# A change to a kernel

A Trainium2 kernel in raw Bass. Each change is traced through the code before it is run; then its result is given, and at the end why.

## The inputs

From the reference program:

~~~python
kernel_name = 'mk_seq_postln_d1_jaxref_r4_1978d0'
~~~

The reference program's inputs, by name, type and shape:

~~~text
L0_attn_x: float32 [4, 1024, 256]
L0_attn_Wq: float32 [256, 256]
L0_attn_Wk: float32 [256, 256]
L0_attn_Wv: float32 [256, 256]
L0_attn_Wfc: float32 [256, 256]
L0_ffn_router_weight: float32 [32, 256]
L0_ffn_router_bias: float32 [32]
L0_ffn_gate_w: float32 [32, 128, 256]
L0_ffn_up_w: float32 [32, 128, 256]
L0_ffn_down_w: float32 [32, 256, 128]
L0_ffn_shared_gate_w: float32 [256, 256]
L0_ffn_shared_up_w: float32 [256, 256]
L0_ffn_shared_down_w: float32 [256, 256]
~~~

## The kernel

This version passes the check below. Parts that the changes do not touch are left out, as marked.

~~~python
from contextlib import ExitStack
import concourse.bass as bass
from concourse import mybir
F32 = mybir.dt.float32
BF16 = mybir.dt.bfloat16
U32 = mybir.dt.uint32
I32 = mybir.dt.int32
ALU = mybir.AluOpType
ACT = mybir.ActivationFunctionType
AX = mybir.AxisListType.X
P = 128
NTOK, DM = 4096, 256
NT = NTOK // P
KC = DM // P
NH = 16
HD = DM // NH
NE, EI = 32, 128
TOPK, NGROUP = 4, 4
# ... lines 19 to 22 left out
CT = 512
CH = NTOK // CT
TPC = CT // P
SLOT = 8
GRP = CT // SLOT
# ... lines 28 to 37 stand in the diff
COUNT_BANKS = (4, 4, 4, 7, 4, 4, 4, 5)
# ... lines 39 to 45 stand in the diff
MAXTILES = NTOK * TOPK // P + NE - 1
EBITS = 5
assert NE == 1 << EBITS
SLOTS = 2 * P
PADS = SLOTS + SLOTS // QUAD
REGION = NTOK + P
XROWS = NE * REGION + P + QUAD * P
PAD_PARTS = 4
assert CH == 8
NOWHERE = 1 << 18
assert MAXTILES + QUAD <= SLOTS
# ... lines 57 to 70 stand in the diff
    xs = nc.dram_tensor("expert_rows", [XROWS, ROW], F32).ap()
    z = nc.dram_tensor("pick_rows", [TOPK * NTOK, DM], F32).ap()
    q_slots = nc.dram_tensor("q_slots", [CH, SLOT, DM, GRP], F32).ap()
    k_slots = nc.dram_tensor("k_slots", [CH, SLOT, DM, GRP], F32).ap()
    v_slots = nc.dram_tensor("v_slots", [CH, SLOT, DM, GRP], F32).ap()
    o_slots = nc.dram_tensor("o_slots", [CH, SLOT, DM, GRP], F32).ap()
    with ExitStack() as ctx:
        def sb(name, shape, dt=F32):
            return ctx.enter_context(nc.sbuf_tensor(name, shape, dt))
        def bank(name):
            return ctx.enter_context(nc.psum_tensor(name, [P, 512], F32))
        def sem(name):
            return ctx.enter_context(nc.semaphore(name))
        def over(tensor, at, *shape):
            size = 1
            for n in shape:
                size *= n
            part = tensor[:, at:at + size]
            if len(shape) == 2:
                return part.rearrange("p (a b) -> p a b", a=shape[0])
            if len(shape) == 3:
                return part.rearrange("p (a b c) -> p a b c", a=shape[0], b=shape[1])
            return part
# ... lines 94 to 99 left out
        wgu_sb = sb("wgu_sb", [P, NE * KC * 2 * EI])
        wd_sb = sb("wd_sb", [P, NE * DM])
        prod = sb("prod", [P, 25 * DM])
        ident = sb("ident", [P, P])
        before_b = sb("before_b", [P, P], BF16)
        ones_b = sb("ones_b", [P, P], BF16)
        iota_e = sb("iota_e", [P, NE])
# ... lines 107 to 145 left out
        sx = sb("sx", [P, NT * DM])
        def x1_of(b):
            return over(sx, b * TPC * DM, TPC, DM)
        stage = sb("stage", [P, TPC, TOPK, ROW])
# ... lines 150 to 160 left out
        bidx = sb("bidx", [P, TPC, 8], U32)
        onehot = sb("onehot", [P, TPC, TOPK, NE], BF16)
        wsel = sb("wsel", [P, TPC, TOPK, NE])
        w4 = sb("w4", [P, TPC, TOPK])
# ... lines 165 to 167 left out
        idw = sb("idw", [P, TPC, TOPK, 2])
        ranks_sb = sb("ranks_sb", [P, TPC + 1, NE])
        rank = sb("rank", [P, TPC, TOPK])
        pos = [sb(f"pos{i}", [P, TPC, TOPK], U32) for i in range(2)]
        late = wsel.rearrange("p t k e -> p (t k e)")
        dstats = [over(late, g * TPC * 6, TPC, 6) for g in range(CH)]
        dmv = [over(late, 192 + g * TPC * 2, TPC, 2) for g in range(CH)]
# ... lines 175 to 181 stand in the diff
        whole = over(prod, 2 * VE, VE + NE)
        ends = over(prod, 3 * VE + NE, NE)
        first_row = over(prod, 3 * VE + 2 * NE, VE + NE)
        lens = over(prod, 4 * VE + 3 * NE, VE)
# ... lines 186 to 192 stand in the diff
        slot_u = sb("slot_u", [P, 2], U32)
        slot_m = sb("slot_m", [P, 2], U32)
        slot_first = sb("slot_first", [P, 2])
        slot_base = sb("slot_base", [P, 2])
        slot_row = sb("slot_row", [P, 4])
        tab = sb("tab", [1, PADS + 8], I32)
        pack = [sb(f"pack{i}", [1, SLOTS // QUAD]) for i in range(2)]
        packed = sb("packed", [1, SLOTS // QUAD], U32)
        before = sb("before", [1, SLOTS // QUAD], U32)
        quadf = sb("quadf", [P, 1], U32)
        ids_last = sb("ids_last", [P, 2], U32)
        ids = [sb(f"ids{i}", [P, 2], U32) for i in range(2)]
        meta = [sb(f"meta{i}", [P, 2, 2]) for i in range(2)]
        kept = [sb(f"kept{i}", [P, 2, 2]) for i in range(2)]
        xtT = [over(prod, i * 2 * DM, 2 * KC * P) for i in range(2)]
        y_sb = [over(prod, (4 + 2 * i) * DM, 2, DM) for i in range(2)]
        xt = [over(prod, 8 * DM + i * 2 * ROW, 2, ROW) for i in range(2)]
        y_last = over(prod, 8 * DM, 2, DM)
        cth = [over(prod, 8 * DM + 4 * ROW + i * 2 * P, 2 * P) for i in range(2)]
        hT = [over(prod, 8 * DM + 4 * ROW + (4 + 2 * i) * P, 2 * P) for i in range(2)]
# ... lines 213 to 222 stand in the diff
        q_wr k_wr v_wr o_wr q_rd k_rd v_rd o_rd
        proj_ready evac s_ready smax qk_shift exp_ready p_sum p_rec p_norm pT ptx_ready o_ready o_copied
        y_ready res_ready st mvs veps_ready rstd_ready nmean_ready x1_ready
        x1T_ps x1T_copied logits_ready eneg_ready gu_ready th_ready gth_ready hs_ready sd_ready sx_ready
        route onehot_ready idw_ready staged rank_ready rk pos_ready scat0 scat1 scat2 scat3
        b tabT tab_ready
        xt0 xt1 cX_ps cX_copied cmeta kept ws_ready ids_ready cgu_ps cth_ready ch_ready cy_ps cy_copied
        yscat0 yscat1
        e_free e_z e_half e_sum
        d_a d_ps dst_ready dmv_ready dveps_ready drstd_ready dnm_ready o2_ready stored""".split()
        S = {name: sem(name) for name in SEMS}
        xT_loaded = [S["xT_loaded0"], S["xT_loaded1"]]
        x_loaded = [S["x_loaded0"], S["x_loaded1"]]
# ... lines 236 to 246 stand in the diff
        def wait_apart(eng, semaphore, value):
            goal = value if isinstance(value, int) else eng.snap(eng.to_reg(value))
            eng.wait_ge(S["consts"], NCONST)
# ... lines 250 to 257 stand in the diff
            return (word // NE ** slot) % NE
        def slot_rows(dram, n):
            return dram[n].rearrange("t r g -> r t g")
        @block.sync
        def _(sp):
# ... lines 263 to 267 left out
            def load_x(n):
                if n >= 2:
                    sp.wait_ge(S["res_ready"], 2 * (n - 1))
                sp.dma_start(x_sb[n % 2][:, :, :],
                             x[n * CT:(n + 1) * CT, :].rearrange("(k p) c -> p k c", p=P))\
                    .then_inc(x_loaded[n % 2], 16)
            def write_slots(dram, tensor, n, done, landed):
                sp.wait_ge(S["evac"], 6 * n + done)
# ... lines 276 to 290 left out
            def read_q(n):
# ... lines 292 to 294 left out
                rows = q_slots[n].rearrange("t (d h) g -> (t d) (h g)", d=HD)
                for half in range(QB):
                    sp.dma_start(Q2[half * 64:(half + 1) * 64, half * 1024:(half + 1) * 1024],
                                 rows[half * 64:(half + 1) * 64, :]).then_inc(S["q_rd"], 16)
            def read_k(n, pairs):
# ... lines 300 to 302 left out
                rows = k_slots[n].rearrange("t (d h) g -> (t d) (h g)", d=HD)
                for pair in pairs:
                    for t in range(2 * pair, 2 * pair + 2):
                        sp.dma_start(K2[t * HD:(t + 1) * HD, (t % KB) * 1024:(t % KB + 1) * 1024],
                                     rows[t * HD:(t + 1) * HD, :]).then_inc(S["k_rd"], 16)
            def read_v(n):
# ... lines 309 to 311 left out
                rows = v_slots[n].rearrange("t (j d) g -> (t j) (d g)", d=HD)
                for c in range(KB):
                    sp.dma_start(V2[c * 32:(c + 1) * 32, c * 1024:(c + 1) * 1024],
                                 rows[c * 32:(c + 1) * 32, :]).then_inc(S["v_rd"], 16)
# ... lines 316 to 421 left out
            sp.wait_ge(S["q_wr"], 32 * CH)
            sp.wait_ge(S["k_wr"], 32 * CH)
            sp.wait_ge(S["v_wr"], 64 * CH)
            sp.dma_start(wd_sb[:, 0:WD_EARLY * DM], wd[:, 0:WD_EARLY * DM]).then_inc(S["big_w"], 16)
            sp.wait_ge(S["s_ready"], 2 * CH)
            width = GU_EARLY * KC * 2 * EI
            sp.dma_start(wgu_sb[:, 0:width], wgu[:, 0:width]).then_inc(S["big_w"], 16)
            write_o(7)
            read_o(7)
            sp.wait_ge(S["o_ready"], 2 * CH)
            sp.wait_ge(S["o_rd"], 32 * CH)
            half = (GU_EARLY + 10) * KC * 2 * EI
            sp.dma_start(wgu_sb[:, width:half], wgu[:, width:half]).then_inc(S["big_w"], 16)
            sp.dma_start(wgu_sb[:, half:], wgu[:, half:]).then_inc(S["big_w"], 16)
            sp.wait_ge(S["y_ready"], 2 * CH)
            sp.dma_start(wd_sb[:, WD_EARLY * DM:WD_LAST * DM], wd[:, WD_EARLY * DM:WD_LAST * DM])\
                .then_inc(S["big_w"], 16)
            for part in range(PAD_PARTS):
                n = NE // PAD_PARTS
                sp.dma_start(xs[0:NE * REGION, :].rearrange("(e r) c -> r e c", r=REGION)
                             [0:P, part * n:(part + 1) * n, :],
                             pad_rows[:, :].unsqueeze(1).broadcast_to([P, n, ROW])).then_inc(S["pads"], 16)
            sp.wait_ge(S["gu_ready"], 2 * (X1T + 1))
            sp.dma_start(wd_sb[:, WD_LAST * DM:NE * DM], wd[:, WD_LAST * DM:NE * DM]).then_inc(S["big_w"], 16)
            quads = n_quads(sp)
            for i in range(TPC):
                sp.wait_ge(scattered[i], 16 * TOPK * CH)
            sp.wait_ge(S["pads"], 16 * (QUAD + PAD_PARTS))
            def load_rows(pair, par, first):
                rows = [sp.value_load(tab[0:1, bass.ds(pair * QUAD + 2 * par + j, 1)], min_val=0, max_val=XROWS - P)
                        for j in range(2)]
                if not first:
                    sp.wait_ge(S["cX_ps"], 2 * pair + par - 1)
                    sp.wait_ge(S["cmeta"], 2 * pair + par - 1)
                for j in range(2):
                    sp.dma_start(xt[par][:, j, :], xs[bass.ds(rows[j], P), :]).then_inc(xt_loaded[par], 16)
            load_rows(0, 0, True)
            load_rows(0, 1, True)
# ... lines 460 to 477 stand in the diff
            pool.memset(Q2, 0.0).then_inc(S["zeros"], 1)
            pool.memset(ident[:, :], 1.0).then_inc(S["consts"], 1)
            pool.memset(before_b[:, :], 1.0).then_inc(S["consts"], 1)
            pool.memset(ones_b[:, :], 1.0).then_inc(S["consts"], 1)
            pool.memset(neg_half[:, :], -0.5).then_inc(S["consts"], 1)
            pool.memset(pad_rows[:, :], 0.0).then_inc(S["consts"], 1)
            pool.iota(iota_e[:, :], [[1, NE]], base=0, channel_multiplier=0,
# ... lines 485 to 487 left out
            pool.iota(outid[:, :, :], [[P * TOPK, TPC], [1, TOPK]], base=0, channel_multiplier=TOPK,
# ... lines 489 to 493 left out
            pool.affine_select(out=ident[:, :], in_=ident[:, :], compare_op=ALU.is_equal, fill=0.0,
# ... lines 495 to 499 left out
            pool.memset(ranks_sb[:, TPC, :], float(P)).then_inc(S["consts"], 1)
# ... lines 501 to 537 left out
            quads = n_quads(pool)
            def scatter_y(pair, par, index, rows):
                wait_apart(pool, S["ids_ready"], pair * 2 + par + 1)
                wait_apart(pool, S["cy_copied"], pair * 2 + par + 1)
                for j in range(2):
                    pool.indirect_dma_start(
                        z, bass.IndirectOffsetOnAxis(ap=index[:, j:j + 1], axis=0),
                        rows[:, j, :], None, bounds_check=TOPK * NTOK - 1,
                        oob_is_err=False).then_inc(y_scattered[par], 16)
            with pool.Fori(0, quads - 1) as quad:
                scatter_y(quad, 0, ids[0], y_sb[0])
                scatter_y(quad, 1, ids[1], y_sb[1])
            scatter_y(quads - 1, 0, ids[0], y_sb[0])
            scatter_y(quads - 1, 1, ids_last, y_last)
            def invert_sums(g, step, first, last):
                pool.wait_ge(S["dveps_ready"], step + 1)
                pool.tensor_tensor(drstd[g][:, first:last], dveps[g][:, first:last], neg_half[:, first:last],
                                   ALU.pow).then_inc(S["drstd_ready"], 1)
            for g in range(CH - 1):
# ... lines 557 to 575 stand in the diff
        def _(act):
            act.wait_ge(S["consts"], NCONST)
            for i in range(QUAD):
                act.dma_start(xs[NE * REGION + (i + 1) * P:NE * REGION + (i + 2) * P, :], pad_rows[:, :])\
# ... lines 580 to 584 left out
            def stage_rows(e, tiles):
                act.wait_ge(S["x1_ready"], TPC * (e + 1))
                act.wait_ge(S["idw_ready"], 2 * e + 2)
                for i in tiles:
                    if e:
                        act.wait_ge(scattered[i], 16 * TOPK * e)
                    act.activation(stage[:, i, :, 0:DM],
                                   x1_of(e)[:, i, :].unsqueeze(1).broadcast_to([P, TOPK, DM]), ACT.Copy)
                    act.activation(stage[:, i, :, ID:ID + 2], idw[:, i, :, :], ACT.Copy).then_inc(S["staged"], 1)
# ... lines 594 to 636 left out
            def tanh_of(b, f):
# ... lines 638 to 640 left out
                elif b >= 2:
                    act.wait_ge(S["proj_ready"], 6 * CH)
# ... lines 643 to 833 left out
            quads = n_quads(act)
# ... lines 835 to 839 left out
            def copy_y(n, par, old, final=False):
                act.wait_ge(S["cy_ps"], n + 1)
                act.wait_ge(S["kept"], n + 1)
                if old is not None:
                    act.wait_ge(y_scattered[par], old)
# ... lines 845 to 848 left out
                last.then_inc(S["cy_copied"], 1)
            def keep_meta(n, par):
                act.wait_ge(S["cmeta"], n + 1)
                if not (isinstance(n, int) and n < 2):
                    act.wait_ge(S["ids_ready"], n - 1)
                    act.wait_ge(S["cy_copied"], n - 1)
                act.activation(kept[par][:, :, :], meta[par][:, :, :], ACT.Copy).then_inc(S["kept"], 1)
            def pairs(quad, par, has_prev, has_next):
                n = quad * 2 + par
                keep_meta(n, par)
                if has_next:
                    copy_xT(n + 1, 1 - par)
                act.wait_ge(S["cgu_ps"], n + 1)
                act.activation(cth[par][:, :], banks[par][:, 0:2 * P], ACT.Silu)\
                    .then_inc(S["cth_ready"], 1)
# ... lines 864 to 886 stand in the diff
                act.wait_ge(S["o2_ready"], step + 1)
                at = g * CT
                act.dma_start(out[at + first * P:at + last * P, :].rearrange("(t p) c -> p t c", p=P),
                              x1_of(g)[:, first:last, :]).then_inc(S["stored"], 16)
            for g in range(CH - 1):
                finish(g, g, 0, TPC)
            finish(CH - 1, CH - 1, 0, 2)
            finish(CH - 1, CH, 2, TPC)
            act.wait_ge(S["stored"], 16 * (CH + 1))
        @block.tensor
        def _(pe):
# ... lines 898 to 1237 left out
            quads = n_quads(pe)
# ... lines 1239 to 1248 left out
            def pairs(quad, par, has_prev, has_next):
                n = quad * 2 + par
                if has_next:
                    transposes(n + 1, 1 - par, quad if par == 0 else quad + 1)
                pe.wait_ge(S["cX_copied"], n + 1)
                pe.wait_ge(S["ws_ready"], n + 1)
                if not (isinstance(n, int) and n < 2):
                    pe.wait_ge(S["ch_ready"], n - 1)
                for j in range(2):
                    for u in range(2):
                        for k in range(KC):
                            c = (j * KC + k) * P
                            w = (2 * k + u) * EI
                            last = mm(banks[par][:, (2 * u + j) * P:(2 * u + j + 1) * P],
                                      ws[par][:, j, w:w + EI], xtT[par][:, c:c + P], k, KC)
                last.then_inc(S["cgu_ps"], 1)
                if par == 0:
                    word[0] = quad_experts(pe, quad)
                if has_prev:
                    down(n - 1, 1 - par, 0 if par else QUAD)
            def down(n, par, slot):
                pe.wait_ge(S["ch_ready"], n + 1)
                if not (isinstance(n, int) and n < 2):
                    pe.wait_ge(S["cy_copied"], n - 1)
                for j in range(2):
                    last = mm(banks[6 + par][:, j * DM:(j + 1) * DM], hT[par][:, j * P:(j + 1) * P],
                              wd_sb[:, bass.ds(expert(word[0], slot + j) * DM, DM)], 0, 1)
                last.then_inc(S["cy_ps"], 1)
            transposes(0, 0, 0)
            quads_with_ends(pe, quads, pairs)
            down(quads * 2 - 1, 1, 2)
            def sum_down(g):
                pe.wait_ge(S["hs_ready"], 2 * (g + 1))
                for t in range(TPC):
                    for k in range(2):
                        pe.matmul(sum_of(g, t), hs_of(g)[:, k, t * P:(t + 1) * P], wsd_sb[:, k, :],
# ... lines 1285 to 1305 stand in the diff
            dve.memset(stage[:, :, :, WT + 1:ROW], 0.0).then_inc(S["cast"], 1)
            dve.wait_ge(S["bits"], 2)
            dve.tensor_scalar(lower[:, :], lower[:, :], 0.0, None, ALU.is_gt).then_inc(S["masks"], 1)
            dve.tensor_scalar(bit_u[:, :], part_u[:, :], 4, 1, ALU.logical_shift_right, ALU.bitwise_and)\
# ... lines 1310 to 1313 left out
            dve.tensor_scalar(t2_mask[:, 0:1], t2_mask[:, 1:2], -1.0, 1.0, ALU.mult, ALU.add).then_inc(S["masks"], 1)
# ... lines 1315 to 1318 left out
            def residual(b, pair):
# ... lines 1320 to 1323 left out
                dve.tensor_tensor(res[:, 2 * pair:2 * pair + 2, :], x_sb[b % 2][:, 2 * pair:2 * pair + 2, :],
                                  banks[OUT_BANKS[pair]][:, :].rearrange("p (i c) -> p i c", c=DM), ALU.add)\
                    .then_inc(S["res_ready"], 1)
            def moments_of(b):
# ... lines 1328 to 1335 left out
                dve.tensor_scalar(vepst[:, :], mvt[:, :, 1], EPS, None, ALU.add).then_inc(S["veps_ready"], 1)
            def negate_mean(b):
                dve.wait_ge(S["rstd_ready"], b + 1)
                dve.scalar_tensor_tensor(out=nmeant[:, :], in0=mvt[:, :, 0], scalar=-1.0, in1=rstdt[:, :],
                                         op0=ALU.mult, op1=ALU.mult).then_inc(S["nmean_ready"], 1)
# ... lines 1341 to 1346 left out
            def shift(p, hf):
                dve.wait_ge(S["s_ready"], 2 * p + hf + 1)
                dve.tensor_reduce(smax[:, hf, :], score_view(hf), AX, ALU.max).then_inc(S["smax"], 1)
                dve.wait_ge(S["smax"], 2 * p + hf + 1)
                dve.tensor_tensor(parts(soft, hf), score_view(hf), spread(smax, hf), ALU.subtract)\
                    .then_inc(S["qk_shift"], 1)
            def weights(p, hf):
                dve.wait_ge(S["exp_ready"], 2 * p + hf + 1)
                dve.tensor_reduce(psum_row[:, hf, :], parts(expd, hf), AX, ALU.add).then_inc(S["p_sum"], 1)
# ... lines 1356 to 1358 left out
                dve.tensor_tensor(parts(soft, hf), parts(expd, hf), spread(prec, hf), ALU.mult)\
# ... lines 1360 to 1364 left out
            def add_shared(e, pair):
                dve.wait_ge(S["staged"], TPC * (e + 1))
                dve.wait_ge(S["sd_ready"], 2 * e + pair + 1)
                at = (TPC * e + 2 * pair) * DM
                dve.tensor_tensor(sx[:, at:at + 2 * DM].rearrange("p (i c) -> p i c", c=DM),
                                  x1_of(e)[:, 2 * pair:2 * pair + 2, :],
                                  banks[DOWN_BANKS[e][pair]][:, :].rearrange("p (i c) -> p i c", c=DM), ALU.add)\
# ... lines 1372 to 1378 stand in the diff
                    .then_inc(S["rk"], 1)
                dve.wait_ge(S["rk"], RK * e + 2)
                dve.tensor_reduce(rank[:, :, :], wsel[:, :, :, :], AX, ALU.add).then_inc(S["rk"], 1)
                dve.wait_ge(S["rk"], RK * e + 3)
                for i in range(TPC):
                    if e >= 2:
                        dve.wait_ge(scattered[i], 16 * TOPK * (e - 1))
                dve.scalar_tensor_tensor(out=pos[e % 2][:, :, :], in0=bidx[:, :, 0:TOPK], scalar=float(REGION),
                                         in1=rank[:, :, :], op0=ALU.mult, op1=ALU.add).then_inc(S["pos_ready"], 1)
            def gated(b, f):
                to = hs_of(b)[:, f, :]
                dve.wait_ge(S["th_ready"], 2 * b + f + 1)
                dve.scalar_tensor_tensor(out=to, in0=to, scalar=1.0, in1=banks[GATE_BANKS[f][0]][:, :],
                                         op0=ALU.add, op1=ALU.mult).then_inc(S["gth_ready"], 1)
                dve.wait_ge(S["gth_ready"], 2 * b + f + 1)
                dve.scalar_tensor_tensor(out=to, in0=to, scalar=0.5, in1=banks[GATE_BANKS[f][1]][:, :],
                                         op0=ALU.mult, op1=ALU.mult).then_inc(S["hs_ready"], 1)
            def route(b, part):
                done = [(0, 3, 25, 34)[part]]
                def at(ins):
                    done[0] += 1
                    return ins.then_inc(S["route"], 1)
                def after():
                    dve.wait_ge(S["route"], b * ROUTE + done[0])
# ... lines 1403 to 1449 left out
                else:
# ... lines 1451 to 1464 left out
                    dve.scalar_tensor_tensor(out=idw[:, :, :, 1], in0=w4[:, :, :], scalar=SCALE,
                                             in1=wrec[:, :].unsqueeze(2).broadcast_to([P, TPC, TOPK]),
                                             op0=ALU.mult, op1=ALU.mult).then_inc(S["idw_ready"], 1)
# ... lines 1468 to 1593 left out
            def at(ins):
                steps[0] += 1
                return ins.then_inc(S["b"], 1)
            def after():
                dve.wait_ge(S["b"], steps[0])
            dve.wait_ge(S["rk"], RK * (CH - 1) + 1)
            total = ranks_sb[:, TPC, :]
# ... lines 1601 to 1608 stand in the diff
            after()
            at(dve.tensor_scalar(whole_u[:, :], behind_u[:, :], 7, None, ALU.logical_shift_right))
            after()
# ... lines 1612 to 1620 stand in the diff
            at(dve.tensor_tensor(jump[:, 0:VE - 1], first_row[:, 1:VE], first_row[:, NE:VE + NE - 1], ALU.subtract))
            at(dve.tensor_scalar(jump[:, VE - 1:VE], first_row[:, VE + NE - 1:VE + NE], -1.0,
                                 float(NE * REGION + P), ALU.mult, ALU.add))
            at(dve.tensor_scalar(slot_base[:, :], slot_col[:, :], float(P), first_row[:, 0:1], ALU.mult, ALU.add))
            after()
            for c in range(2):
                at(dve.tensor_scalar(past[:, c, :], tend[:, :], slot_col[:, c:c + 1], None, ALU.is_le))
            after()
            at(dve.tensor_reduce(slot_e[:, :], past[:, :, :], AX, ALU.add))
            at(dve.tensor_tensor(pend[:, :, :], past[:, :, :],
                                 jump[:, :].unsqueeze(1).broadcast_to([P, 2, VE]), ALU.mult))
            after()
            at(dve.tensor_scalar(slot_u[:, :], slot_e[:, :], 0.0, None, ALU.add))
            at(dve.tensor_reduce(slot_first[:, :], pend[:, :, :], AX, ALU.add))
            after()
            at(dve.tensor_scalar(slot_m[:, :], slot_u[:, :], NE - 1, None, ALU.bitwise_and))
            at(dve.tensor_tensor(slot_row[:, 0:2], slot_base[:, :], slot_first[:, :], ALU.add))
# ... lines 1638 to 1653 stand in the diff
                at(dve.scalar_tensor_tensor(out=to, in0=pack[j % 2][:, :], scalar=float(NE),
                                            in1=experts[:, :, j], op0=ALU.mult, op1=ALU.add))
            after()
            tab_u = tab[0:1, :].bitcast(U32)
            at(dve.tensor_scalar(before[:, 1:], packed[:, 0:SLOTS // QUAD - 1], 2 * EBITS, QUAD * EBITS,
                                 ALU.logical_shift_right, ALU.logical_shift_left))
# ... lines 1660 to 1665 stand in the diff
            add_shared(4, 1)
            gated(6, 0)
            gated(6, 1)
            gated(7, 0)
            gated(7, 1)
            quads = n_quads(dve)
# ... lines 1672 to 1676 left out
            def find_weights(quad, slot):
                word = quad_experts(dve, quad)
                return [dve.snap(dve.to_reg(expert(word, slot + j) * (KC * 2 * EI)), min_val=0,
                                 max_val=(NE - 1) * KC * 2 * EI) for j in range(2)]
            def copy_weights(par, found):
                for j in range(2):
                    last = dve.tensor_copy(ws[par][:, j, :], wgu_sb[:, bass.ds(found[j], KC * 2 * EI)])
                last.then_inc(S["ws_ready"], 1)
            def label_rows(n, par, old, final=False):
                dve.wait_ge(S["kept"], n + 1)
                if old is not None:
                    dve.wait_ge(y_scattered[par], old)
                to = ids_last if final else ids[par]
                dve.tensor_copy(to[:, :], kept[par][:, :, 0]).then_inc(S["ids_ready"], 1)
            def pairs(quad, par, has_prev, has_next, more=True, beside=None):
                n = quad * 2 + par
                if has_next:
                    copy_meta(n + 1, 1 - par, quad + par)
                dve.wait_ge(S["cth_ready"], n + 1)
                if not (isinstance(n, int) and n < 2):
                    dve.wait_ge(S["cy_ps"], n - 1)
                dve.tensor_tensor(hT[par][:, :], cth[par][:, :], banks[par][:, 2 * P:4 * P], ALU.mult)\
                    .then_inc(S["ch_ready"], 1)
                if has_prev:
                    first = isinstance(n, int) and n < 3
                    label_rows(n - 1, 1 - par, None if first else (quad * 32 if par else quad * 32 - 32))
                if beside:
                    beside()
                if more:
# ... lines 1706 to 1717 stand in the diff
                    .then_inc(S["e_half"], 1)
                dve.wait_ge(S["e_half"], tile + 1)
# ... lines 1720 to 1749 stand in the diff
                                         in1=drstd[g][:, first:last], op0=ALU.mult, op1=ALU.mult)\
# ... lines 1751 to 1761 stand in the diff
                    dve.wait_ge(S["dst_ready"], TPC * g + t + 1)
                    dve.bn_aggr(dmv[g][:, t, :], dstats[g][:, t, :]).then_inc(S["dmv_ready"], 1)
# ... lines 1764 to 1790 stand in the diff
            scale_mean(7, 7, 0, 2)
            scale_mean(7, 8, 2, TPC)
ROUTE = 39
RK = 3
BSTEPS = 22
def kernel(L0_attn_x, L0_attn_Wq, L0_attn_Wk, L0_attn_Wv, L0_attn_Wfc, L0_ffn_router_weight,
# ... lines 1797 to 1806 left out
    x = arr(L0_attn_x).reshape(NTOK, DM)
# ... lines 1808 to 1811 left out
    ins = {
        "xT": x.reshape(CH, CT, KC, P).transpose(0, 3, 2, 1).reshape(CH * P, KC * CT),
# ... lines 1814 to 1833 left out
~~~

## The check

Each version is built for the chip and then run in the instruction-level simulator with its race detector on. The run must end, and the outputs must be finite and agree with the reference within bounds. A version can fail by a data race, a semaphore race, a deadlock, NaN or inf, wrong values, a read of memory that it has not written, or a refusal by the build. The simulator fills memory that was never written with NaN and refuses most reads of bytes that still belong to an earlier tile.

## Change 1, to the kernel above

~~~diff
--- before.py
+++ after.py
@@ -28,10 +28,10 @@
 QB, KB = 2, 4
 HALF = 2
 SUP = GRP // 4 // HALF
-FIRST_CHUNKS = 4
-FIRST_TILES = FIRST_CHUNKS * TPC
-CLASSES = FIRST_CHUNKS + 2
-VE = CLASSES * NE
+EARLY_CHUNKS = CH - 1
+EARLY_TILES = EARLY_CHUNKS * TPC
+ONLY_ROWS = 5
+VE = CH * NE
 GATE_BANKS = ((6, 7), (0, 1))
 VALUE_BANKS = OUT_BANKS = (4, 5)
 LOGITS_BANK = 3
@@ -39,7 +39,7 @@
 DOWN_BANKS = ((5, 4), (5, 4), (5, 4), (5, 4), (5, 4))
 X1T = 4
 DOWN_AT_ONCE = 5
-SUM_BANKS = {4: 6, 5: 0, 6: 2, 7: 4}
+SUM_BANKS = {5: 0, 6: 2, 7: 4}
 ROW = DM + 8
 ID, WT = DM, DM + 1
 QUAD = 4
@@ -57,14 +57,14 @@
 def groups_behind(c):
     left = NTOK * TOPK - (c + 1) * CT * TOPK
     return -(-(left - NE * (P - 1)) // P) // QUAD
-SUM_LAG = 3
-SUM_GROUPS = FIRST_TILES
-SUM_START = SUM_GROUPS + 1
-for _t in range(FIRST_TILES):
-    assert SUM_START - _t + SUM_LAG <= groups_behind(_t // TPC)
-LATE_GROUPS = groups_behind(FIRST_CHUNKS)
-COUNTED_FROM = SUM_START + SUM_LAG + 2
-assert LATE_GROUPS == 4 and NTOK * TOPK // P // QUAD > COUNTED_FROM
+MIN_QUADS = NTOK * TOPK // P // QUAD
+MAX_QUADS = (MAXTILES + QUAD - 1) // QUAD
+MIN_LATER = min(groups_behind(c) + TPC * c if c < CH - 2 else TPC * c for c in range(CH - 1)) - 2
+MAX_LATER = EARLY_TILES - 2
+MIN_BEGIN = CT * TOPK // P // QUAD + 1
+MAX_BEGIN = MAX_QUADS - 1 - MIN_LATER
+LEFT_FROM = MIN_LATER + 1
+assert MIN_LATER == 18 and MIN_BEGIN >= 3 and LEFT_FROM + 2 * QUAD < EARLY_TILES
 def chunk(n):
     return 0 <= n < CH
 def build(nc, xT, x, wqkv, wfc, wr, rbias, wsgu, wsd, wgu, wd, out):
@@ -175,7 +175,7 @@
         dveps = [over(late, 256 + g * TPC, TPC) for g in range(CH)]
         drstd = [over(late, 288 + g * TPC, TPC) for g in range(CH)]
         dnm = [over(late, 320 + g * TPC, TPC) for g in range(CH)]
-        cums = sb("cums", [P, CLASSES - 1, NE])
+        cums = sb("cums", [P, CH - 1, NE])
         region_e = sb("region_e", [P, NE])
         behind_u = over(prod, 0, VE).bitcast(U32)
         whole_u = over(prod, VE, VE).bitcast(U32)
@@ -186,7 +186,12 @@
         tend = over(prod, 5 * VE + 3 * NE, VE)
         past = over(prod, 6 * VE + 3 * NE, 2, VE)
         pend = over(prod, 8 * VE + 3 * NE, 2, VE)
-        assert 10 * VE + 3 * NE <= 2048
+        done_u = over(prod, 10 * VE + 3 * NE, CH).bitcast(U32)
+        done_q = over(prod, 10 * VE + 3 * NE + CH, CH).bitcast(U32)
+        done = over(prod, 10 * VE + 3 * NE + 2 * CH, CH)
+        lead = over(prod, 10 * VE + 3 * NE + 3 * CH, CH)
+        most = over(prod, 10 * VE + 3 * NE + 4 * CH, 1)
+        assert 10 * VE + 3 * NE + 4 * CH + 1 <= 3072 and 2 * VE <= KC * DM
         jump = over(wfc_sb.rearrange("p k c -> p (k c)"), 0, VE)
         ones_v = over(wfc_sb.rearrange("p k c -> p (k c)"), VE, VE)
         slot_e = sb("slot_e", [P, 2])
@@ -213,10 +218,8 @@
         ws = [over(prod, 8 * DM + 4 * ROW + 8 * P + i * 2 * KC * 2 * EI, 2, KC * 2 * EI) for i in range(2)]
         early_z = wsgu_sb.rearrange("p k c -> p (k c)")
         early_sum = wqkv_sb.rearrange("p k c -> p (k c)")[:, 2 * CT:2 * CT + 2 * DM]
-        zt = {g: over(wgu_sb, (g - 5) * TPC * TOPK * DM, TPC * TOPK, DM).rearrange("p (t k) c -> p t k c", k=TOPK)
-              for g in range(FIRST_CHUNKS + 1, CH)}
-        zt[FIRST_CHUNKS] = over(stage.rearrange("p t k r -> p (t k r)"), 0, TPC * TOPK, DM)\
-            .rearrange("p (t k) c -> p t k c", k=TOPK)
+        zt = over(wgu_sb, 3 * TPC * TOPK * DM, TPC * TOPK, DM).rearrange("p (t k) c -> p t k c", k=TOPK)
+        assert (EARLY_TILES - LEFT_FROM) * TOPK * DM <= 3 * TPC * TOPK * DM
         banks = [bank(f"bank{i}") for i in range(8)]
         tr_ps = banks[4]
         SEMS = """xT_loaded0 xT_loaded1 x_loaded0 x_loaded1 qkv_w small_w big_w consts pads cast zeros bits masks
@@ -236,11 +239,11 @@
         scattered = [S[f"scat{i}"] for i in range(TPC)]
         xt_loaded = [S["xt0"], S["xt1"]]
         y_scattered = [S["yscat0"], S["yscat1"]]
-        z_loaded = {g: [sem(f"z_loaded{g}_{t}") for t in range(TPC)] for g in range(FIRST_CHUNKS, CH)}
+        z_loaded = [sem(f"z_loaded{t}") for t in range(TPC)]
         NSMALL = 5 * 16
         NCONST = 13
         NBIG = 6
-        QUADS = PADS
+        QUADS, BEGIN, LATER, DONE = PADS, PADS + 1, PADS + 2, PADS + 3
         block = ctx.enter_context(nc.Block())
         def sum_of(g, t):
             return banks[SUM_BANKS[g] + t // 2][:, (t % 2) * DM:(t % 2 + 1) * DM]
@@ -250,8 +253,11 @@
             eng.wait_ge(semaphore, goal)
         def n_quads(eng):
             eng.wait_ge(S["tab_ready"], 1)
-            return eng.value_load(tab[0:1, QUADS:QUADS + 1], min_val=NTOK * TOPK // P // QUAD - COUNTED_FROM,
-                                  max_val=(MAXTILES + QUAD - 1) // QUAD - COUNTED_FROM) + COUNTED_FROM
+            return eng.value_load(tab[0:1, QUADS:QUADS + 1], min_val=MIN_QUADS, max_val=MAX_QUADS)
+        def first_group(eng):
+            return eng.value_load(tab[0:1, BEGIN:BEGIN + 1], min_val=MIN_BEGIN, max_val=MAX_BEGIN)
+        def later_groups(eng):
+            return eng.value_load(tab[0:1, LATER:LATER + 1], min_val=MIN_LATER, max_val=MAX_LATER)
         def quad_experts(eng, quad):
             return eng.value_load(tab[0:1, bass.ds(quad + SLOTS, 1)], min_val=0, max_val=NE ** (QUAD + 2) - 1)
         def expert(word, slot):
@@ -460,18 +466,21 @@
             with sp.Fori(1, quads) as quad:
                 load_rows(quad, 0, False)
                 load_rows(quad, 1, False)
-            def load_picks(g):
-                for t in range(TPC):
-                    at = (g * TPC + t) * P
-                    sp.dma_start(zt[g][:, t, :, :], z.rearrange("(n k) c -> n k c", k=TOPK)[at:at + P, :, :])\
-                        .then_inc(z_loaded[g][t], 16)
+            later = later_groups(sp)
+            done_before_last = sp.value_load(tab[0:1, DONE:DONE + 1], min_val=MIN_BEGIN, max_val=MAX_QUADS)
+            sp.wait_ge(S["ws_ready"], quads * 2)
             for par in range(2):
-                sp.wait_ge(y_scattered[par], quads * 32 - 32 * LATE_GROUPS)
-            load_picks(FIRST_CHUNKS)
+                sp.wait_ge(y_scattered[par], done_before_last * 32)
+            with sp.Fori(later + 1, EARLY_TILES) as tile:
+                sp.dma_start(wgu_sb[:, bass.ds((tile - LEFT_FROM) * (TOPK * DM), TOPK * DM)],
+                             z.rearrange("(n k) c -> n (k c)", k=TOPK)[bass.ds(tile * P, P), :])\
+                    .then_inc(S["e_z"], 16)
             for par in range(2):
                 sp.wait_ge(y_scattered[par], quads * 32)
-            for g in range(FIRST_CHUNKS + 1, CH):
-                load_picks(g)
+            for t in range(TPC):
+                at = (EARLY_TILES + t) * P
+                sp.dma_start(zt[:, t, :, :], z.rearrange("(n k) c -> n k c", k=TOPK)[at:at + P, :, :])\
+                    .then_inc(z_loaded[t], 16)
         @block.gpsimd
         def _(pool):
             pool.memset(V2, 0.0).then_inc(S["zeros"], 1)
@@ -557,19 +566,12 @@
                 invert_sums(g, g, 0, TPC)
             invert_sums(CH - 1, CH - 1, 0, 2)
             invert_sums(CH - 1, CH, 2, TPC)
-        def quads_with_ends(eng, quads, body, beside=None):
+        def quads_with_ends(eng, quads, body):
             body(0, 0, False, True)
             body(0, 1, True, True)
-            with eng.Fori(1, quads - (SUM_START if beside else 1)) as quad:
+            with eng.Fori(1, quads - 1) as quad:
                 body(quad, 0, True, True)
                 body(quad, 1, True, True)
-            if beside:
-                with eng.Fori(0, SUM_GROUPS) as tile:
-                    quad = eng.snap(eng.to_reg(quads - SUM_START + tile))
-                    body(quad, 0, True, True)
-                    beside(quad, tile, 0)
-                    body(quad, 1, True, True)
-                    beside(quad, tile, 1)
             body(quads - 1, 0, True, True)
             body(quads - 1, 1, True, False)
         @block.scalar
@@ -864,23 +866,35 @@
                 if has_prev:
                     first = isinstance(n, int) and n < 3
                     copy_y(n - 1, 1 - par, None if first else (quad * 32 if par else quad * 32 - 32))
-            def load_early(quad, tile, par):
-                if par:
-                    return
+            def load_early(quad, tile):
                 act.wait_ge(S["e_free"], tile + 1)
                 for i in range(2):
-                    act.wait_ge(y_scattered[i], quad * 32 - 32 * SUM_LAG)
+                    act.wait_ge(y_scattered[i], quad * 32 - 32)
                 act.dma_start(early_z[:, :], z.rearrange("(n k) c -> n (k c)", k=TOPK)[bass.ds(tile * P, P), :])\
                     .then_inc(S["e_z"], 16)
+            begin = first_group(act)
+            later = later_groups(act)
             copy_xT(0, 0)
-            quads_with_ends(act, quads, pairs, load_early)
+            pairs(0, 0, False, True)
+            pairs(0, 1, True, True)
+            with act.Fori(1, begin) as quad:
+                pairs(quad, 0, True, True)
+                pairs(quad, 1, True, True)
+            with act.Fori(0, later) as tile:
+                quad = act.snap(act.to_reg(begin + tile))
+                pairs(quad, 0, True, True)
+                load_early(quad, tile)
+                pairs(quad, 1, True, True)
+            pairs(quads - 1, 0, True, True)
+            load_early(quads - 1, later)
+            pairs(quads - 1, 1, True, False)
             act.wait_ge(S["cX_ps"], quads * 2 - 1)
             copy_y(quads * 2 - 1, 1, None, True)
             def finish(g, step, first, last):
                 act.wait_ge(S["dnm_ready"], step + 1)
                 for t in range(first, last):
                     at = (g * TPC + t) * DM
-                    row = sx[:, at:at + DM] if g < FIRST_CHUNKS else sum_of(g, t)
+                    row = sx[:, at:at + DM] if g < ONLY_ROWS else sum_of(g, t)
                     done = act.activation(sx[:, at:at + DM], row, ACT.Identity, bias=dnm[g][:, t:t + 1],
                                           scale=drstd[g][:, t:t + 1])
                 done.then_inc(S["o2_ready"], 1)
@@ -1285,21 +1299,20 @@
                                   start=(k == 0 and t % 2 == 0), stop=False)
             def sum_rows(g):
                 for t in range(TPC):
-                    pe.wait_ge(S["d_a"], TPC * (g - FIRST_CHUNKS) + t + 1)
+                    if g == CH - 1:
+                        pe.wait_ge(z_loaded[t], 16)
                     at = (g * TPC + t) * DM
-                    pe.matmul(sum_of(g, t), ident[:, :], sx[:, at:at + DM], start=(g < DOWN_AT_ONCE), stop=False)
-                    for k in range(2):
-                        last = pe.matmul(sum_of(g, t), ident[:, :], zt[g][:, t, k, :], start=False,
-                                         stop=(k == 1 and (g < DOWN_AT_ONCE or t % 2 == 1)))
+                    last = pe.matmul(sum_of(g, t), ident[:, :], sx[:, at:at + DM], start=False,
+                                     stop=(g < CH - 1 and t % 2 == 1))
+                    for k in range(TOPK if g == CH - 1 else 0):
+                        last = pe.matmul(sum_of(g, t), ident[:, :], zt[:, t, k, :], start=False,
+                                         stop=(k == TOPK - 1 and t % 2 == 1))
                     last.then_inc(S["d_ps"], 1)
-            sum_down(5)
-            pe.wait_ge(S["cy_copied"], quads * 2)
-            sum_rows(4)
-            sum_down(6)
-            sum_down(7)
-            sum_rows(5)
-            sum_rows(6)
-            sum_rows(7)
+            for g in range(ONLY_ROWS, CH):
+                sum_down(g)
+            pe.wait_ge(S["e_sum"], EARLY_TILES)
+            for g in range(ONLY_ROWS, CH):
+                sum_rows(g)
         @block.vector
         def _(dve):
             dve.memset(K2, 0.0).then_inc(S["zeros"], 1)
@@ -1372,7 +1385,7 @@
                     .then_inc(S["sx_ready"], 1)
             def place(e):
                 dve.wait_ge(S["rk"], RK * e + 1)
-                if e < CLASSES - 1:
+                if e < CH - 1:
                     dve.tensor_copy(cums[:, e, :], ranks_sb[:, TPC, :])
                 dve.tensor_tensor(wsel[:, :, :, :], onehot[:, :, :, :],
                                   ranks_sb[:, 0:TPC, :].unsqueeze(2).broadcast_to([P, TPC, TOPK, NE]), ALU.mult)\
@@ -1601,8 +1614,8 @@
             def classes(tensor, n):
                 return tensor.rearrange("p (c e) -> p c e", c=n)
             at(dve.tensor_scalar(behind_u[:, 0:NE], total, -1.0, None, ALU.add))
-            at(dve.tensor_tensor(classes(behind_u[:, NE:], CLASSES - 1),
-                                 total.unsqueeze(1).broadcast_to([P, CLASSES - 1, NE]), cums[:, :, :], ALU.subtract))
+            at(dve.tensor_tensor(classes(behind_u[:, NE:], CH - 1),
+                                 total.unsqueeze(1).broadcast_to([P, CH - 1, NE]), cums[:, :, :], ALU.subtract))
             at(dve.memset(whole[:, VE:], 0.0))
             at(dve.memset(ones_v[:, :], 1.0))
             at(dve.tensor_tensor(ends[:, :], region_e[:, :], total, ALU.add))
@@ -1612,9 +1625,9 @@
             at(dve.tensor_copy(whole[:, 0:VE], whole_u[:, :]))
             after()
             at(dve.tensor_tensor(lens[:, :], whole[:, 0:VE], whole[:, NE:], ALU.subtract))
-            at(dve.scalar_tensor_tensor(out=classes(first_row, CLASSES + 1), in0=classes(whole, CLASSES + 1),
+            at(dve.scalar_tensor_tensor(out=classes(first_row, CH + 1), in0=classes(whole, CH + 1),
                                         scalar=-float(P),
-                                        in1=ends[:, :].unsqueeze(1).broadcast_to([P, CLASSES + 1, NE]),
+                                        in1=ends[:, :].unsqueeze(1).broadcast_to([P, CH + 1, NE]),
                                         op0=ALU.mult, op1=ALU.add))
             after()
             at(dve.tensor_tensor_scan(tend[:, :], ones_v[:, :], lens[:, :], 0.0, ALU.mult, ALU.add))
@@ -1638,16 +1651,27 @@
             after()
             at(dve.tensor_copy(slot_row[:, 2:4], slot_m[:, :]))
             assert steps[0] == BSTEPS
+            at(dve.tensor_scalar(done_u[:, :], classes(tend, CH)[:, :, NE - 1], float(QUAD - 1), None, ALU.add))
             gated(5, 0)
+            after()
+            at(dve.tensor_scalar(done_q[:, :], done_u[:, :], 2, None, ALU.logical_shift_right))
+            after()
+            at(dve.tensor_copy(done[:, :], done_q[:, :]))
+            after()
+            at(dve.scalar_tensor_tensor(out=lead[:, :], in0=iota_e[:, 0:CH], scalar=-float(TPC), in1=done[:, :],
+                                        op0=ALU.mult, op1=ALU.add))
+            after()
+            at(dve.tensor_reduce(most[:, :], lead[:, :], AX, ALU.max))
             gated(5, 1)
             dve.wait_ge(S["tabT"], 1)
             at(dve.tensor_copy(tab[0:1, 0:SLOTS], tr_ps[0:1, 0:SLOTS]))
             experts = tr_ps[0:1, SLOTS:2 * SLOTS].rearrange("p (q j) -> p q j", j=QUAD)
             at(dve.tensor_copy(pack[0][:, :], experts[:, :, QUAD - 1]))
-            at(dve.tensor_scalar(quadf[:, :], tend[:, VE - 1:VE], float(QUAD - 1 - COUNTED_FROM * QUAD), None, ALU.add))
             after()
-            at(dve.tensor_scalar(tab[0:1, QUADS:QUADS + 1].bitcast(U32), quadf[0:1, :], 2, None,
-                                 ALU.logical_shift_right))
+            at(dve.tensor_copy(tab[0:1, QUADS:QUADS + 1], done[0:1, CH - 1:CH]))
+            at(dve.tensor_copy(tab[0:1, DONE:DONE + 1], done[0:1, CH - 2:CH - 1]))
+            at(dve.tensor_scalar(tab[0:1, BEGIN:BEGIN + 1], most[0:1, :], 1.0, None, ALU.add))
+            at(dve.tensor_scalar(tab[0:1, LATER:LATER + 1], most[0:1, :], -1.0, done[0:1, CH - 1:CH], ALU.mult, ALU.add))
             for j in (2, 1, 0):
                 after()
                 to = packed[:, :] if j == 0 else pack[(j + 1) % 2][:, :]
@@ -1660,6 +1684,8 @@
             at(dve.tensor_copy(tab_u[:, SLOTS:SLOTS + 1], packed[:, 0:1]))
             after()
             at(dve.tensor_tensor(tab_u[:, SLOTS + 1:PADS], before[:, 1:], packed[:, 1:], ALU.bitwise_or))
+            after()
+            at(dve.tensor_scalar(tab[0:1, LATER:LATER + 1], tab[0:1, LATER:LATER + 1], 2.0, None, ALU.subtract))
             after()
             dve.memset(quadf[:, :], 0.0).then_inc(S["tab_ready"], 1)
             add_shared(4, 0)
@@ -1706,12 +1732,14 @@
                     found = find_weights(quad + 1, 2 * par)
                     dve.wait_ge(S["cgu_ps"], n + 1)
                     copy_weights(par, found)
-            def sum_halves(tile):
-                dve.wait_ge(S["e_z"], tile * 16 + 16)
+            def sum_halves(tile, rows):
                 if not isinstance(tile, int):
                     dve.wait_ge(S["e_sum"], tile)
-                dve.tensor_tensor(early_sum[:, :], early_z[:, 0:2 * DM], early_z[:, 2 * DM:], ALU.add)\
+                dve.tensor_tensor(early_sum[:, :], rows[:, 0:2 * DM], rows[:, 2 * DM:4 * DM], ALU.add)\
                     .then_inc(S["e_free"], 1)
+            def sum_loaded(tile):
+                dve.wait_ge(S["e_z"], tile * 16 + 16)
+                sum_halves(tile, early_z)
             def sum_row(tile):
                 dve.wait_ge(S["e_free"], tile + 2)
                 dve.tensor_tensor(early_sum[:, 0:DM], early_sum[:, 0:DM], early_sum[:, DM:], ALU.add)\
@@ -1720,30 +1748,32 @@
                 dve.tensor_tensor(sx[:, bass.ds(tile * DM, DM)], sx[:, bass.ds(tile * DM, DM)], early_sum[:, 0:DM],
                                   ALU.add).then_inc(S["e_sum"], 1)
             dve.memset(slot_first[:, :], 0.0).then_inc(S["e_free"], 1)
+            begin = first_group(dve)
+            later = later_groups(dve)
             copy_meta(0, 0, 0)
             dve.wait_ge(S["big_w"], 16 * NBIG)
             copy_weights(0, find_weights(0, 0))
             copy_weights(1, find_weights(0, 2))
             pairs(0, 0, False, True)
             pairs(0, 1, True, True)
-            with dve.Fori(1, quads - SUM_START) as quad:
+            with dve.Fori(1, begin) as quad:
                 pairs(quad, 0, True, True)
                 pairs(quad, 1, True, True)
-            first = dve.snap(dve.to_reg(quads - SUM_START))
-            pairs(first, 0, True, True)
-            pairs(first, 1, True, True, beside=lambda: sum_halves(0))
-            with dve.Fori(1, SUM_GROUPS) as tile:
-                quad = dve.snap(dve.to_reg(quads - SUM_START + tile))
+            pairs(begin, 0, True, True)
+            pairs(begin, 1, True, True, beside=lambda: sum_loaded(0))
+            with dve.Fori(1, later) as tile:
+                quad = dve.snap(dve.to_reg(begin + tile))
                 pairs(quad, 0, True, True, beside=lambda: sum_row(tile - 1))
-                pairs(quad, 1, True, True, beside=lambda: sum_halves(tile))
-            pairs(quads - 1, 0, True, True, False, lambda: sum_row(SUM_GROUPS - 1))
+                pairs(quad, 1, True, True, beside=lambda: sum_loaded(tile))
+            pairs(quads - 1, 0, True, True, False, lambda: sum_row(later - 1))
             pairs(quads - 1, 1, True, False, False)
             label_rows(quads * 2 - 1, 1, None, True)
-            def add_picks(g, tiles):
-                for t in tiles:
-                    dve.wait_ge(z_loaded[g][t], 16)
-                    dve.tensor_tensor(zt[g][:, t, 0:2, :], zt[g][:, t, 0:2, :], zt[g][:, t, 2:4, :], ALU.add)\
-                        .then_inc(S["d_a"], 1)
+            sum_loaded(later)
+            sum_row(later)
+            dve.wait_ge(S["e_z"], 16 * EARLY_TILES)
+            with dve.Fori(later + 1, EARLY_TILES) as tile:
+                sum_halves(tile, wgu_sb[:, bass.ds((tile - LEFT_FROM) * (TOPK * DM), TOPK * DM)])
+                sum_row(tile)
             def scale_mean(g, step, first, last):
                 dve.wait_ge(S["drstd_ready"], step + 1)
                 dve.scalar_tensor_tensor(out=dnm[g][:, first:last], in0=dmv[g][:, first:last, 0], scalar=-1.0,
@@ -1751,11 +1781,11 @@
                     .then_inc(S["dnm_ready"], 1)
             def moments(g, first, last):
                 for t in range(first, last):
-                    if g < FIRST_CHUNKS:
+                    if g < ONLY_ROWS:
                         at = (g * TPC + t) * DM
                         row = sx[:, at:at + DM]
                     else:
-                        dve.wait_ge(S["d_ps"], TPC * (g - FIRST_CHUNKS) + 2 * (t // 2) + 2)
+                        dve.wait_ge(S["d_ps"], TPC * (g - ONLY_ROWS) + 2 * (t // 2) + 2)
                         row = sum_of(g, t)
                     dve.bn_stats(dstats[g][:, t, :], row).then_inc(S["dst_ready"], 1)
                 for t in range(first, last):
@@ -1764,27 +1794,20 @@
                 dve.wait_ge(S["dmv_ready"], TPC * g + last)
                 dve.tensor_scalar(dveps[g][:, first:last], dmv[g][:, first:last, 1], EPS, None, ALU.add)\
                     .then_inc(S["dveps_ready"], 1)
-            dve.wait_ge(S["e_sum"], FIRST_TILES)
+            dve.wait_ge(S["e_sum"], EARLY_TILES)
             moments(0, 0, TPC)
             moments(1, 0, TPC)
-            add_picks(4, range(TPC))
+            scale_mean(0, 0, 0, TPC)
             moments(2, 0, TPC)
-            scale_mean(0, 0, 0, TPC)
+            scale_mean(1, 1, 0, TPC)
             moments(3, 0, TPC)
-            scale_mean(1, 1, 0, TPC)
             scale_mean(2, 2, 0, TPC)
-            add_picks(5, (0, 1))
+            moments(4, 0, TPC)
             scale_mean(3, 3, 0, TPC)
-            moments(4, 0, TPC)
-            add_picks(5, (2, 3))
+            moments(5, 0, TPC)
             scale_mean(4, 4, 0, TPC)
-            add_picks(6, (0, 1))
-            moments(5, 0, TPC)
-            add_picks(6, (2, 3))
-            add_picks(7, (0, 1))
+            moments(6, 0, TPC)
             scale_mean(5, 5, 0, TPC)
-            moments(6, 0, TPC)
-            add_picks(7, (2, 3))
             moments(7, 0, 2)
             scale_mean(6, 6, 0, TPC)
             moments(7, 2, TPC)
~~~

### Trace

1. Hunks, in order.
- Constants: EARLY_TILES 28, ONLY_ROWS 5, VE 256. SUM_BANKS loses chunk 4. MIN/MAX bounds are added.
- `cums` grows to 7 rows. `done_u`, `done_q`, `done`, `lead` and `most` go into `prod`.
- `zt` becomes one buffer in `wgu_sb`; `z_loaded` becomes four semaphores.
- `tab` gets BEGIN, LATER and DONE; `n_quads` is unshifted.
- SP: a dynamic loop loads left-over tiles into `wgu_sb` on `e_z`, then loads chunk 7.
- `quads_with_ends` loses `beside`. ACT writes out its loops, and `load_early` has lag 1.
- PE: `sum_down` for 5 to 7, a wait on `e_sum`, then `sum_rows`.
- DVE: eight classes, new table words, new early-sum loops, and reordered moments.

2. Constants. `groups_behind(0)`: 14336-4064=10272, 81 tiles, 20 groups. For c=1..5 it is 16, 12, 8, 4, 0, each 20 after adding 4c. For c=6 only 24 is taken. The minimum is 20, so MIN_LATER=18 and the assert holds. MIN_BEGIN=5, MAX_QUADS=40, MAX_BEGIN=21, LEFT_FROM=19, and 19+8=27<28. PADS=320, so words 320 to 323 lie inside `tab` of 328.

3. `prod` space. `pend` ends at 10*256+96=2656 and `most` at 2689, under 3072. `xt` starts at 2048 and overlaps `pend` and `done`. Does SP fill `xt` while DVE still reads them? SP passes `n_quads`, which waits `tab_ready`; that is incremented after the final `after()`, when every counted step has completed. Closed for the printed users. `jump` and `ones_v` need 512 columns of `wfc_sb`, which has 2*256. Other users of `prod` at that time are in omitted lines.

4. Table arithmetic. `ranks_sb[:, TPC, :]` starts at 128, so class 0 gives ceil(count/128), and class c+1 gives whole tiles lying after chunk c. `done[c]` is therefore the groups needed for chunks up to c. `most` is max(done[c]-4c), BEGIN is most+1, and LATER is done[7]-most, less 2 in a later step. Thus begin+later=quads-1. The c=7 term keeps later at or below 26. Each step's inputs are followed by `after()` before use: `most` is read by BEGIN after the `after()` that follows the `pack` copy. The tables are consistent.

5. Loop trips. With quads=36 and most=14: begin=15, later=20. ACT runs quads 0, 1..14, 15..34, 35. DVE runs 0, 1..14, 15, 16..34, 35. Both cover 36. `ws_ready` is 2 from the start plus 2 for each of quads 0..34, total 72 = quads*2, which SP's `sp.wait_ge(S["ws_ready"], quads * 2)` can meet. SP's loads into `wgu_sb` follow the last weight copy. Offsets run from 2048 (tile 21) to 9216, below `zt` at 12288.

6. Are early picks complete? Tile t loads at quad most+1+t after `quad * 32 - 32`, meaning most+t groups on each parity. `done[c] <= most + 4c <= most + t`. `copy_y` waits for the previous scatter of its parity before refilling `y_sb`, so these counts are not mixed. For quads-1, the wait of (quads-2)*32 precedes the unpaced pair of final parity-1 scatters. Closed.

7. SP's wait on `done_before_last * 32`. The last parity-1 scatter uses `y_last` and `ids_last` with `old` None, so it can be in flight beside the scatter of group quads-2. If done[6]=quads-1, the wait for (quads-1)*32 on `yscat1` could be met by a mixture of both. If class 7 has no whole tile, done[6]=quads and the total is exact. This hazard depends on the data: possible, not certain.

8. `e_free` and `e_sum`. One memset gives 1, and `sum_halves(t)` takes it to t+2, which `sum_row(t)` waits for. `load_early(t)` waits t+1, after `sum_halves(t-1)`. `sum_row(later)` leaves `e_sum` at later+1, and the last loop carries it to 28. Closed.

9. `e_z` now has two issuers. ACT: `load_early(quads - 1, later)` issues a load to `early_z` with +16. SP: `with sp.Fori(later + 1, EARLY_TILES) as tile:` issues loads with `.then_inc(S["e_z"], 16)`. DVE's `sum_loaded(later)` waits `e_z >= later*16+16`. With later=20, tile 19 was already consumed at 320 and the wait is for 336. Is SP's first load, tile 21, held until ACT's load of tile 20 has landed, or until DVE has passed 336?

10. SP's gates are `ws_ready` at 72 and both `y_scattered` at done[6]*32. `ws_ready` reaches 72 in DVE's pairs(34, 1), before sum_loaded(20). In the strongest case done[6]=36, the last scatter is needed. It waits `cy_copied` from ACT's final `copy_y` and `ids_ready` from `label_rows(quads * 2 - 1, ...)`. ACT's copy comes after it issued its load, but ACT never waits on `e_z`. DVE's `label_rows` stands before `sum_loaded(later)`. So neither gate shows that tile 20 landed. The Trainium skill's DMA page says issue order does not give completion order, and that two in-flight DMAs sharing a semaphore can satisfy a wait early.

11. Consequence: SP's +16, or part of it, can raise `e_z` to 336 while ACT's transfer into `early_z` is incomplete. `sum_halves` would then read bytes the DMA still writes. later is at most 26, so SP always has at least one load and the two increments are unordered on every input. The later wait for `16 * EARLY_TILES` is a full total and sound, but comes after.

12. Remaining places. PE: `sum_down(5)` uses banks 0 and 1 after `down` waited `ch_ready`; `sum_down(6)` and `sum_down(7)` use banks 2 to 5, of which bank 2's transpose copies were awaited through `cX_copied`, and banks 4 and 5 were last read by DVE's `add_shared(4, 1)` and `add_shared(4, 0)`, before the `ch_ready` that `down` waited for; y banks 6 and 7 are not reused. `sum_of(g, t)` accumulates with starts only on even t and k=0, one per bank. Chunks 5 and 6 add `sx`, which holds picks after `e_sum` reaches 28, and chunk 7 adds its four picks. `d_ps` counts from chunk 5 agree with `TPC * (g - ONLY_ROWS)`. Closed.

13. Ranking: the unordered pair of increments on `e_z` before DVE's wait for tile `later` holds on every schedule. The mixture on `yscat1` is only possible. A data race on `early_z` would follow from the same hole, but the semaphore is the root. The forecast is a semaphore race on `e_z`.

Verdict before the run: it fails with a semaphore race (chance of passing: 10 in 100).

### Result

The version failed with a semaphore race.

~~~text
SemaphoreRace: DVE (I-6381) waits for semaphore $182 e_z >= 384, which can be met by Activation (I-2102) (incremented it to 384) and also by SP (I-632) (incremented it to 448): on hardware the wait may pass after either.
~~~

## Trying a fix

Steps 9 to 11 found it: DVE's wait for 384 gives `later` = 23; Activation's load reaches 384, SP's fourth leftover load 448. SP must follow that wait, which `e_free` shows. With `later` = 23, `done[6]` is at most quads-1 and may be exactly that, so step 7's unordered final scatter may need ordering too.

~~~diff
--- before.py
+++ after.py
@@ -470,4 +470,5 @@
             done_before_last = sp.value_load(tab[0:1, DONE:DONE + 1], min_val=MIN_BEGIN, max_val=MAX_QUADS)
             sp.wait_ge(S["ws_ready"], quads * 2)
+            sp.wait_ge(S["e_free"], later + 2)
             for par in range(2):
                 sp.wait_ge(y_scattered[par], done_before_last * 32)
@@ -890,5 +891,5 @@
             pairs(quads - 1, 1, True, False)
             act.wait_ge(S["cX_ps"], quads * 2 - 1)
-            copy_y(quads * 2 - 1, 1, None, True)
+            copy_y(quads * 2 - 1, 1, quads * 32 - 32, True)
             def finish(g, step, first, last):
                 act.wait_ge(S["dnm_ready"], step + 1)
~~~

`sum_halves(later)` raises `e_free` to `later + 2` after DVE's wait on `e_z`, so every SP increment follows that wait. The next `e_free` increments follow SP's loads. The final `copy_y` waits for group quads-2's parity-1 scatter, so its own scatter can no longer mix into SP's count. Neither wait depends on what it holds back, so no deadlock is expected. A fault in left-out lines or in the new table words remains the main risk. Chance of passing: 84 in 100.

The patched version ran through, but was refused by a rule of the check.

~~~text
negative_wait: it waits on a semaphore against a negative constant, or a register that may be negative, for which a chip waits for ever: leave such a wait out: ['Activation_tmp_2015', 'Activation_tmp_2031', 'Activation_tmp_2068', 'Activation_tmp_2070', 'Activation_tmp_2073', 'Activation_tmp_2087', 'Activation_tmp_2089', 'Activation_tmp_2119', 'Activation_tmp
~~~

### A second try, on top of the first

The semaphore race is gone: the patched version ran through, and a rule on possibly negative waits now shows. The printed list is cut; every name in it is Activation's. Change 1 removed the offset `COUNTED_FROM` from `n_quads` and loads `begin` bare. The rule likely takes a loaded word as at least 0 whatever its `min_val`. Then `pairs(quads - 1, 0, True, True)` waits for 2*quads-3 and quads*32-64, the first try's `copy_y` for quads*32-32, and the loop from `begin` for 2*begin-1 and begin*32-32. The same expressions stand on DVE, and quads-1 on PE. A repair must put the lower bounds back into the expressions: store quads less 32 and begin less 5, and add these after loading. `later` and `done_before_last` enter no wait below 0.

~~~diff
--- before.py
+++ after.py
@@ -254,7 +254,7 @@
         def n_quads(eng):
             eng.wait_ge(S["tab_ready"], 1)
-            return eng.value_load(tab[0:1, QUADS:QUADS + 1], min_val=MIN_QUADS, max_val=MAX_QUADS)
+            return eng.value_load(tab[0:1, QUADS:QUADS + 1], min_val=0, max_val=MAX_QUADS - MIN_QUADS) + MIN_QUADS
         def first_group(eng):
-            return eng.value_load(tab[0:1, BEGIN:BEGIN + 1], min_val=MIN_BEGIN, max_val=MAX_BEGIN)
+            return eng.value_load(tab[0:1, BEGIN:BEGIN + 1], min_val=0, max_val=MAX_BEGIN - MIN_BEGIN) + MIN_BEGIN
         def later_groups(eng):
             return eng.value_load(tab[0:1, LATER:LATER + 1], min_val=MIN_LATER, max_val=MAX_LATER)
@@ -1670,7 +1670,7 @@
             at(dve.tensor_copy(pack[0][:, :], experts[:, :, QUAD - 1]))
             after()
-            at(dve.tensor_copy(tab[0:1, QUADS:QUADS + 1], done[0:1, CH - 1:CH]))
+            at(dve.tensor_scalar(tab[0:1, QUADS:QUADS + 1], done[0:1, CH - 1:CH], -float(MIN_QUADS), None, ALU.add))
             at(dve.tensor_copy(tab[0:1, DONE:DONE + 1], done[0:1, CH - 2:CH - 1]))
-            at(dve.tensor_scalar(tab[0:1, BEGIN:BEGIN + 1], most[0:1, :], 1.0, None, ALU.add))
+            at(dve.tensor_scalar(tab[0:1, BEGIN:BEGIN + 1], most[0:1, :], float(1 - MIN_BEGIN), None, ALU.add))
             at(dve.tensor_scalar(tab[0:1, LATER:LATER + 1], most[0:1, :], -1.0, done[0:1, CH - 1:CH], ALU.mult, ALU.add))
             for j in (2, 1, 0):
~~~

With loaded words at 0 or more, quads is at least 32 and begin at least 5, so the smallest printed wait values become 61 and 9. The 16384 picks fill at least 128 tiles, so quads-32 is never negative; chunk 0 alone needs four groups, so begin-5 is not either. Loop bounds and step counts keep their values. The risk is that the rule also objects to a loop variable starting at `later + 1`, or to a left-out wait. Chance of passing: 83 in 100.

The patched version passed the check.

The run confirms that no race is found with SP waiting for `later + 2` and the offsets restored; it was not run on a chip. The fault is cured with more order than needed: the leftover loads fill `wgu_sb`, not `early_z`, so they lose their overlap with tile `later`'s load and `sum_halves(later)`. The final `copy_y` waits though only its scatter needs to; that hunk was not tested alone. The first try's "SP must follow that wait" is too strict: SP's increments could instead follow Activation's counted ones, or use another semaphore. The second try's 61 is one too high: in `pairs(quads - 1, 0, True, True)`, PE's `down(n - 1, ...)` waits for 2*quads-4, which is 60 at the least.

## Why change 1 failed

An increment that a wait did not count is safe if it comes after that wait, or after the increments that it counted. SP's were ordered after neither. The skill's DMA page agrees: two DMAs in flight on one semaphore can fill each other's count. A chip could thus add picks that have not landed (not run).

In the passing kernel only ACT raised `e_z`, each load held by `e_free` until DVE had used the previous one; SP's loads of picks used `z_loaded`.

The second rule, from the check, is that a waited register must not be one that may be negative. The values themselves were not: quads is at least 32 and begin at least 5. The second try therefore leaves every wait at the value it had, and only quiets this rule. Before the change `COUNTED_FROM`, added after the load, kept that visible in the expressions.

The trace in hindsight. The forecast was right, and steps 9 to 11 decided it. The hand example used `later` 20; the run had 23, by the same arithmetic.

The trace missed the second fault: step 1 noted that `n_quads` is unshifted, but no step asked what bound the waits at `quads - 1` and `begin` then have. Step 3's other users of `prod` rested on left-out lines.

Step 7's doubt needs `done[6]` to be exactly quads-1. The run's `later` allows that value without showing it. The patched version closes the doubt, since the last scatter on `yscat1` now follows the earlier ones.

To carry over. When a change adds loads to a DMA semaphore that already counts others, check for each partial wait on it that every increment it does not count is ordered after that wait, or after the increments that it counts. When it drops an offset from a loaded count, check that every wait formed from it still has a visible lower bound of 0 or more.
